# A change to a kernel

A Trainium2 kernel in raw Bass. Each change is traced through the code before it is run; then its result is given, and at the end why.

## The inputs

The reference program's inputs, by name, type and shape:

~~~text
L0_attn_hidden_states: float32 [2, 2048, 256]
L0_attn_Wq: float32 [256, 256]
L0_attn_bq: float32 [256]
L0_attn_Wk: float32 [256, 256]
L0_attn_bk: float32 [256]
L0_attn_Wv: float32 [256, 256]
L0_attn_bv: float32 [256]
L0_ffn_W_r: float32 [256, 256]
L0_ffn_W_k: float32 [256, 256]
L0_ffn_W_v: float32 [256, 256]
L0_ffn_mu_r: float32 [256]
L0_ffn_mu_k: float32 [256]
~~~

## The kernel

This version passes the check below. Parts that the changes do not touch are left out, as marked.

~~~python
import itertools
from contextlib import ExitStack
import numpy as np
import concourse.bass as bass
from concourse import mybir
F32 = mybir.dt.float32
BF16 = mybir.dt.bfloat16
ALU = mybir.AluOpType
ACT = mybir.ActivationFunctionType
AX = mybir.AxisListType
BATCH, SEQ, DIM = 2, 2048, 256
HEADS, HEAD_DIM = 16, 16
PAIRS = HEAD_DIM // 2
P = 128
CHUNKS = DIM // P
TOK = 512
HALF = SEQ // 2
BLOCKS = SEQ // TOK
TILES = SEQ // P
TPB = TOK // P
ALL_HEADS = BATCH * HEADS
LAST = ALL_HEADS - 1
A_GROUPS = BATCH * BLOCKS
PARTS = 3
BAND_GROUPS = [(a, PARTS - a) for a in range(PARTS)]
LOADS = 2 * PARTS
ROWS = sum(reps for _, reps in BAND_GROUPS) * HEAD_DIM
ROWS_M = ROWS + PARTS
VCOLS = 32
SCALE = float(HEAD_DIM) ** -0.5
EPS = 1e-5
DMA = 16
QUAD = 4
QUADS = ALL_HEADS // QUAD
QUAD_ROWS = QUAD * HEAD_DIM
QUAD_STEPS = 6
STACKS = 4
STAGES = 8
UNITS = TILES * BLOCKS
SCORE_BANKS = 3
PV_CREDIT = 2
RING_CREDIT = 2
MAX_UNITS = 2 * TILES
LEAD = 3
EARLY = 2 * LEAD
NEG_CYCLE = TILES - LEAD + 1
CTX_BUFS = 2
R_AHEAD = 2
FLIPS = 4 * 4
POOL_BLOCKS = 2
RECIP_CYCLE = 4
STAT_HEAD, STAT_CYCLE = HEADS + 1, 8
FLIP_HEAD, FLIP_CYCLES = HEADS + 8, (6, 10)
MIXED_BUFS = 3
GATE_BUFS = 3
POOL_OUT = BLOCKS
END = A_GROUPS - 1
LATE = TPB - 2
def projections():
    for b in range(BATCH):
        first = b * QUADS // BATCH
        yield from (("qk", first, n) for n in range(BLOCKS))
        if b == 0:
            yield from (("v", b, n) for n in range(TILES // 2))
        yield from (("qk", g, n) for g in range(first + 1, first + QUADS // BATCH) for n in range(BLOCKS))
        if b > 0:
            yield from (("v", b, n) for n in range(TILES // 2))
WORK = list(projections())
EARLY_V = BLOCKS + TILES // 2
BEFORE_MAXIMA = EARLY_V + 1
FIRST_ORDER = [0, 1, BLOCKS, 2, 3]
PLACE = {n: place for place, n in enumerate([*FIRST_ORDER, *range(len(FIRST_ORDER), len(WORK))])}
STORED = {(g, n): s for s, (g, n) in enumerate((g, n) for kind, g, n in WORK if kind == "qk" and g > 0)}
def period_ops(h):
    for kt in range(TILES):
        ops = []
        for u in (2 * kt + EARLY, 2 * kt + EARLY + 1):
            if u < MAX_UNITS:
                if h + 1 <= LAST:
                    ops.append(("max", h + 1, u))
                    if u == MAX_UNITS - 1:
                        ops.append(("cut", h + 1, 0))
            elif h + 2 <= LAST:
                ops.append(("max", h + 2, u - MAX_UNITS))
        if 0 < h < LAST and kt == 0:
            ops.insert(1, ("turn", h - 1, 0))
        if 0 < h < LAST and kt == RECIP_CYCLE:
            ops.append(("recip", h - 1, 0))
        if kt == STAT_CYCLE and 0 <= h - STAT_HEAD < POOL_BLOCKS * TPB:
            ops.append(("stat", h - STAT_HEAD, 0))
        flip = (h - FLIP_HEAD) * len(FLIP_CYCLES)
        if kt in FLIP_CYCLES and 0 <= flip < POOL_BLOCKS * TPB:
            ops.append(("flip", flip + FLIP_CYCLES.index(kt), 0))
        yield ops
OPENING = [("max", 0, u) for u in range(MAX_UNITS)] + [("cut", 0, 0)]
OPENING += [("max", 1, 0), ("max", 1, 1), ("neg", 0, 0)] + [("max", 1, u) for u in range(2, EARLY)]
HELD_BACK = (("max", 0, MAX_UNITS - 1), ("max", 1, 1), ("max", 1, 2), ("max", 1, 3), ("max", 1, 4))
def ring_len(ops):
    return sum(kind in ("max", "neg") for kind, _, _ in ops)
RING_BASE = [ring_len(OPENING)]
FIRST_NEG_READ = ring_len(OPENING[:OPENING.index(("neg", 0, 0)) + 1])
for _h in range(ALL_HEADS):
    RING_BASE.append(RING_BASE[_h] + sum(ring_len(_ops) for _ops in period_ops(_h)))
RING_TOTAL = RING_BASE[ALL_HEADS]
def neg_place(h):
    return NEG_CYCLE, BLOCKS - 1 if h < LAST else 0
def item(h, kt, j):
    return h * UNITS + kt * BLOCKS + j + h + (h < LAST and (kt, j) >= neg_place(h + 1))
def neg_item(h):
    return item(h - 1, *neg_place(h)) - 1
def stacked(h):
    return DMA * LOADS * (h // STACKS + 1 + (h % STACKS == 0))
def build(nc, x_tok, x_ch, w_qk, b_qk, w_v, b_v, w_rkv, mu, cos_t, sin_t, ident, ident_h, out):
    raw_d = nc.dram_tensor("qk_raw", (QUADS, P, SEQ), F32, kind="Internal").ap()
    with ExitStack() as ctx:
        def sb(name, shape, dt=F32):
            return ctx.enter_context(nc.sbuf_tensor(name, shape, dt))
        def pb(name, shape):
            return ctx.enter_context(nc.psum_tensor(name, shape, F32))
        def sem(name):
            return ctx.enter_context(nc.semaphore(name))
        v_all = sb("v_all", [P, ALL_HEADS, TILES, HEAD_DIM])
        xz = sb("xz", [P, BATCH * TILES * DIM])
        q_stack = sb("q_stack", [P, STACKS, SEQ], BF16)
        k_stack = sb("k_stack", [P, STACKS, SEQ], BF16)
# ... lines 126 to 130 left out
        id16 = sb("id16", [P, P], BF16)
        w_qk_s = sb("w_qk_s", [P, CHUNKS, QUADS // BATCH * P])
        w_v_s = sb("w_v_s", [P, CHUNKS, DIM])
        b_qk_s = sb("b_qk_s", [P, QUADS // BATCH + 1])
        b_v_s = sb("b_v_s", [P, DIM])
        w_rkv_s = sb("w_rkv_s", [P, 3, CHUNKS, DIM])
# ... lines 137 to 145 left out
        eps_s = sb("eps_s", [P, TILES])
        minus_half = sb("minus_half", [P, TILES])
        recip = sb("recip", [P, CTX_BUFS, TILES])
        stats = sb("stats", [P, BATCH * TILES, 6])
        moments = sb("moments", [P, BATCH * TILES, 2])
        rstd = sb("rstd", [P, BATCH * TILES])
        rstd2 = sb("rstd2", [P, BATCH * TILES])
        shift = sb("shift", [P, (A_GROUPS - POOL_OUT) * TPB])
        x_s = xz[:, :].rearrange("p (b c t) -> p b c t", b=BATCH, c=CHUNKS)
        z_all = xz[:, :].rearrange("p (t b d) -> p t b d", b=BATCH, d=DIM)
        stage = probs[:, :, :, :].rearrange("p g j t -> p (g j) t")
        cuts = rope[:, 0:3 * SEQ].bitcast(BF16).rearrange("p (b a t) -> p b a t", b=2, a=PARTS)
# ... lines 158 to 162 left out
        def cut(words):
            a = rope[:, taken[0]:taken[0] + words]
            taken[0] += words
            return a
# ... lines 167 to 196 left out
        w_first_in = sem("w_first_in")
        b_first_in = sem("b_first_in")
        x_first_in = sem("x_first_in")
        w_qk_in = sem("w_qk_in")
        w_v_in = sem("w_v_in")
        b_v_in = sem("b_v_in")
        tables_in = [sem(f"tables_in{i}") for i in range(BLOCKS)]
# ... lines 204 to 228 left out
        neg_ready = sem("neg_ready")
        neg_step = sem("neg_step")
        neg_cut = sem("neg_cut")
        recip_ready = sem("recip_ready")
        ctx_ready = sem("ctx_ready")
        x_tok_in = sem("x_tok_in")
        z_ready = sem("z_ready")
        c_in = sem("c_in")
        c_small = sem("c_small")
        stat_step = sem("stat_step")
        moments_ready = sem("moments_ready")
        eps_added = sem("eps_added")
        rstd_ready = sem("rstd_ready")
        rstd2_ready = sem("rstd2_ready")
        y_pool_ready = sem("y_pool_ready")
        flip_ready = sem("flip_ready")
        y_landed = [sem(f"y_landed{n}") for n in range(BLOCKS)]
        y_late_ready = sem("y_late_ready")
        y_ready = sem("y_ready")
        y_turned = sem("y_turned")
        y_ch_ready = sem("y_ch_ready")
        edge_ready = sem("edge_ready")
        prev_ready = sem("prev_ready")
        mixed_ready = sem("mixed_ready")
        r_ready = sem("r_ready")
# ... lines 254 to 267 left out
        def after(eng, signal, count):
            if count > 0:
                eng.wait_ge(signal, count)
        def half_of(i):
            return slice(i * HALF, (i + 1) * HALF)
        def block_of(n):
            return slice(n * TOK, (n + 1) * TOK)
        def z_tile(tile):
            return z_all[:, tile % TILES, tile // TILES, :]
        def z_block(n):
            t = n % BLOCKS * TPB
            return z_all[:, t:t + TPB, n // BLOCKS, :]
        @block.sync
        def _(sp):
            def load_x(n):
                b, t = n // BLOCKS, n % BLOCKS * TOK
                sp.dma_start(x_s[:, b, :, t:t + TOK], x_ch[:, :, n * TOK:(n + 1) * TOK].rearrange("c p t -> p c t"))\
                    .then_inc(x_in[n], DMA)
            def load_part(h, part, t):
# ... lines 287 to 290 left out
                for a, reps in BAND_GROUPS:
                    rows = slice(first * HEAD_DIM, (first + reps) * HEAD_DIM)
                    first += reps
                    if a == part:
                        sp.dma_start(q_stack[rows, buf, t], q[:, a:a + 1, :].broadcast_to([HEAD_DIM, reps, t.stop - t.start]))\
# ... lines 296 to 300 left out
            def load_stacks(h):
                for part in range(PARTS):
                    yield from load_part(h, part, slice(0, SEQ))
            def store_raw(n):
                _, g, t = WORK[n]
                s = STORED[g, t]
                sp.wait_ge(evacuated, n - BLOCKS + 1)
                sp.dma_start(raw_d[g, :, t * TOK:(t + 1) * TOK], stage[:, s % STAGES, :])\
                    .then_inc(stage_out[s % STAGES], DMA)
            def load_raw(g):
                for n in range(BLOCKS):
                    s = STORED[g, n]
                    sp.wait_ge(stage_out[s % STAGES], (s // STAGES + 1) * DMA)
                if g == 1:
                    sp.wait_ge(low_ready, BLOCKS)
                else:
                    sp.wait_ge(quad_ready, g - 1)
                sp.dma_start(raw, raw_d[g, :, :]).then_inc(raw_in, DMA)
                for e in range(2):
                    sp.dma_start(swapped[e::2, :], raw_d[g, 1 - e::2, :]).then_inc(raw_in, DMA)
            def load_neg(h):
                if h == 0:
                    sp.wait_ge(ring_freed, RING_CREDIT + FIRST_NEG_READ)
                else:
                    sp.wait_ge(exps_done, SCORE_BANKS + neg_item(h) + 1)
                sp.dma_start(q_stack[ROWS:ROWS_M, h % STACKS, :], neg_rows[0:PARTS * TILES, :])\
                    .then_inc(neg_in[h % STACKS], DMA)
            for c, signal in enumerate((x_first_in, x_in[0])):
                sp.dma_start(x_s[:, 0, c, 0:TOK], x_ch[c, :, 0:TOK]).then_inc(signal, DMA)
            def load_tables(n):
                t = block_of(n)
                sp.dma_start(cos_s[:, t], cos_t[:, t]).then_inc(tables_in[n], DMA)
                sp.dma_start(sin_s[:, t], sin_t[:, t]).then_inc(tables_in[n], DMA)
            load_tables(0)
            load_x(1)
            sp.dma_start(w_v_s[:, :, :], w_v.rearrange("(c p) n -> p c n", p=P)).then_inc(w_v_in, DMA)
            load_tables(1)
            for n in range(2, BLOCKS):
                load_x(n)
                load_tables(n)
            for dst, src, signal in (
                    (w_qk_s[:, :, P:], w_qk.rearrange("(c p) m -> p c m", p=P)[:, :, P:], w_qk_in),
                    (b_v_s[:, :], b_v.partition_broadcast(P), b_v_in),
                    (id32[:, :], ident, ident_in), (id16[:, :], ident_h, ident_in)):
                sp.dma_start(dst, src).then_inc(signal, DMA)
            for i in range(2):
                for part, signal in enumerate((high_ready, mid_ready, low_ready)):
                    sp.wait_ge(signal, 2 * (i + 1))
                    for _ in load_part(0, part, half_of(i)):
                        pass
            for n in range(BLOCKS, A_GROUPS):
                load_x(n)
            others = (x for h in range(1, QUAD) for x in load_stacks(h))
            for n, (kind, g, t) in enumerate(WORK):
                if kind == "qk" and g > 0:
                    store_raw(n)
                    for _ in range(2):
                        next(others, None)
                    if (g, t) == (1, BLOCKS - 1):
                        load_raw(1)
            load_neg(0)
            sp.wait_ge(evacuated, len(WORK) - BLOCKS)
            for b in range(BATCH):
                sp.dma_start(z_all[:, :, b, :], x_tok[b * SEQ:(b + 1) * SEQ, :].rearrange("(t p) d -> p t d", p=P))\
                    .then_inc(x_tok_in, DMA)
            sp.dma_start(w_rkv_s[:, :, :, :], w_rkv.rearrange("w (c p) n -> p w c n", p=P)).then_inc(c_in, DMA)
            sp.dma_start(mu_s[:, :, :], mu).then_inc(c_in, DMA)
            def land(n):
                sp.wait_ge(flip_ready, (n + 1) * TPB)
                after(sp, edge_ready, n if n > 1 else 0)
                src = flipped_y[:, n % 2, :].rearrange("p (m b t) -> p b m t", m=CHUNKS * TPB, t=VCOLS)
                dst = y_ch[:, n % 2].rearrange("p c (q a t) -> p a (c q) t", q=TPB, t=VCOLS)
                for a in range(P // VCOLS):
                    for b in range(P // VCOLS):
                        sp.dma_start(dst[b * VCOLS:(b + 1) * VCOLS, a], src[a * VCOLS:(a + 1) * VCOLS, b])\
                            .then_inc(y_landed[n], DMA)
            for h in range(LAST):
                load_neg(h + 1)
                if h % QUAD == 0 and 2 + h // QUAD < QUADS:
                    load_raw(2 + h // QUAD)
                if h + STACKS < ALL_HEADS:
# ... lines 382 to 398 left out
            for q in range(LATE, TPB):
                sp.wait_ge(last_ready, q - LATE + 1)
                sp.dma_start(out_t[:, END * TPB + q, :], z_block(END)[:, q]).then_inc(out_done, DMA)
            sp.wait_ge(out_done, DMA * (END + 1 + TPB - LATE))
        @block.tensor
        def _(pe):
            pe.sem_inc(pv_done, PV_CREDIT)
            def project(n):
# ... lines 407 to 412 left out
                if kind == "qk":
                    b, t = a * BATCH // QUADS, i * TOK
                    m = a % (QUADS // BATCH) * P
                    if n == 0:
                        pe.wait_ge(w_first_in, DMA)
                        pe.wait_ge(x_first_in, DMA)
                    else:
                        pe.wait_ge(x_in[b * BLOCKS + i], DMA)
                    if (a, i) == (1, 0):
                        pe.wait_ge(w_qk_in, DMA)
                    for c in range(CHUNKS):
                        if n == 0 and c > 0:
# ... lines 425 to 428 left out
                else:
                    if (a, i) == (0, 0):
                        pe.wait_ge(w_v_in, DMA)
                    pe.wait_ge(x_in[a * BLOCKS + i // 2], DMA)
                    for k in range(2):
# ... lines 434 to 453 left out
            def negatives(h, bank):
                pe.wait_ge(neg_cut, h + 1)
                rows = neg_cuts[:, :, :].rearrange("p a t -> p (a t)")
                for g in range(0, PARTS * TILES, VCOLS):
                    top = min(g + VCOLS, PARTS * TILES)
                    mm = pe.matmul(bank[g:top, 0:P], rows[:, g:top], id16[:, :], start=True, stop=True)
                return mm
            def ring_ops(ops, k):
                for kind, h, unit in ops:
                    if kind == "max":
                        yield from maximum(k, h, unit)
                        k += 1
                    elif kind == "neg":
                        pe.wait_ge(ring_freed, k + 1)
                        negatives(h, ring_ps[k % 2]).then_inc(ring_filled, 1)
                        k += 1
                        yield
            def pv(h, kt):
                for j in range(BLOCKS):
                    pe.wait_ge(exps_done, SCORE_BANKS + item(h, kt, j) + 1)
                    mm = pe.matmul(pv_ps[j * VCOLS:(j + 1) * VCOLS, :], v_aug[:, h % 2, kt, :],
                                   probs[:, kt % 2, j, :], start=kt == 0, stop=kt == TILES - 1,
                                   skip_group_check=True)
                mm.then_inc(pv_done, 1)
            def turn(n):
                pe.wait_ge(y_ready, n - BLOCKS + 1)
                if n == BLOCKS:
                    pe.wait_ge(gate_ready, R_AHEAD)
                after(pe, y_ch_ready, n - BLOCKS)
                for c in range(CHUNKS):
                    for q in range(TPB):
                        mm = pe.transpose(turn_ps[:, c * TOK + q * P:c * TOK + (q + 1) * P],
                                          y_blk[n][:, q, c * P:(c + 1) * P], id32[:, :])
                mm.then_inc(y_turned, 1)
# ... lines 488 to 502 left out
            def period(h):
# ... lines 504 to 534 left out
                if h == LAST:
                    for _ in first_r:
                        pass
            def pv_before(h, kt):
                if kt > 0:
                    if kt == 1:
                        if h == 0:
                            pe.wait_ge(evacuated, len(WORK) - BLOCKS)
                        pe.wait_ge(v_aug_ready, h + 1)
                        after(pe, pv_turned, h)
                    pv(h, kt - 1)
                elif h > 0:
                    pv(h - 1, TILES - 1)
# ... lines 548 to 581 left out
            def project_key(n):
                pe.wait_ge(mixed_ready, n + 1)
                if n == END - 1:
                    pe.wait_ge(y_ch_ready, BLOCKS)
                elif n == END:
                    pe.wait_ge(relu_ready, CHUNKS * (n - 1))
                else:
# ... lines 589 to 594 left out
            def last_value():
                pe.wait_ge(key_ready, END + 1)
                for q in range(TPB):
                    if q % (TPB - 1) == 0:
                        pe.wait_ge(gated_ready, 2 * END - 1 + (q > 0))
                    for c in range(CHUNKS):
                        mm = pe.matmul(last_value_ps[q][:, 0:DIM], key_act[:, END % 2, c, q * P:(q + 1) * P],
                                       w_rkv_s[:, 2, c, :], start=c == 0, stop=c == CHUNKS - 1)
                    mm.then_inc(kv_ready, 1)
            project_key(0)
            for n in range(END - 2):
                if BLOCKS <= n + R_AHEAD + 1 < A_GROUPS:
                    turn(n + R_AHEAD + 1)
                for _ in project_r(n + R_AHEAD, P):
                    pass
                value(n)
                project_key(n + 1)
            for n in (END - 2, END - 1):
                project_key(n + 1)
                value(n)
            for _ in project_r(END, P):
                pass
            last_value()
        @block.scalar
        def _(act):
            act.dma_start(w_qk_s[:, :, 0:P], w_qk.rearrange("(c p) m -> p c m", p=P)[:, :, 0:P]).then_inc(w_first_in, DMA)
            act.dma_start(b_qk_s[:, :], b_qk).then_inc(b_first_in, DMA)
            act.wait_ge(b_first_in, DMA)
            def take(n):
                kind, a, i = WORK[n]
                bank = banks[n]
                act.wait_ge(projected, PLACE[n] + 1)
                if kind == "v":
                    dst = v_all[:, a * HEADS:(a + 1) * HEADS, 2 * i:2 * i + 2, :].rearrange("p h t d -> p t h d")
                    ins = act.copy(dst, bank.rearrange("p (t h d) -> p t h d", t=2, d=HEAD_DIM))
                else:
                    q = a % (QUADS // BATCH)
                    s = STORED[a, i]
                    after(act, stage_out[s % STAGES], s // STAGES * DMA)
                    dst = stage[:, s % STAGES, :]
                    ins = act.activation(dst, bank, ACT.Identity, bias=b_qk_s[:, q:q + 1])
                ins.then_inc(evacuated, 1)
            def cut_high(n):
                t = block_of(n)
                act.wait_ge(rot_ready, n + 1)
                act.activation(cuts[:, 0, 0, t], raw[:, t], ACT.Copy).then_inc(high_ready, 1)
            def cut_mid(n):
                t = block_of(n)
                act.wait_ge(rest_ready, n + 1)
                act.activation(cuts[:, 0, 1, t], raw[:, t], ACT.Copy).then_inc(mid_ready, 1)
# ... lines 645 to 662 left out
            def period(h):
                for kt in range(TILES):
                    act.wait_ge(pv_done, h * TILES + kt + 1)
                    for j in range(BLOCKS):
                        if h < LAST and (kt, j) == neg_place(h + 1):
                            copy_neg(h + 1)
                        n = item(h, kt, j)
                        act.wait_ge(scores_ready, n + 1)
                        act.activation(probs[:, kt % 2, j, :], score_ps[n % SCORE_BANKS][:, :], ACT.Exp,
                                       scale=SCALE).then_inc(exps_done, 1)
            def copy_neg(h):
                n = neg_item(h)
                act.wait_ge(scores_ready, n + 1)
                act.wait_ge(neg_in[(h - 1) % STACKS], ((h - 1) // STACKS + 1) * DMA)
                act.copy(neg_rows[0:PARTS * TILES, :], score_ps[n % SCORE_BANKS][0:PARTS * TILES, 0:P])\
                    .then_inc(exps_done, 1)
            for h in range(ALL_HEADS):
                period(h)
            def take_turned(n):
                act.wait_ge(y_turned, n - BLOCKS + 1)
                act.wait_ge(edge_ready, n)
                for c in range(CHUNKS):
                    ins = act.copy(y_ch[:, n % 2, c, :], turn_ps[:, c * TOK:(c + 1) * TOK])
                ins.then_inc(y_ch_ready, 1)
                act.wait_ge(y_ch_ready, n - BLOCKS + 1)
                act.wait_ge(mixed_ready, n)
                for w in range(2):
                    for c in range(CHUNKS):
                        ins = act.mul(prev_part[:, w, c, 1:], y_ch[:, n % 2, c, 0:TOK - 1], mu_c[:, w, c:c + 1])
                ins.then_inc(prev_ready, 1)
            def sigmoid(n):
                act.wait_ge(r_ready, n + 1)
                after(act, gated_ready, 2 * (n - GATE_BUFS + 1))
                act.activation(gate[:, n % GATE_BUFS].rearrange("p t d -> p (t d)"), r_ps[n][:, :], ACT.Sigmoid)\
                    .then_inc(gate_ready, 1)
            def last_sigmoid(half):
                t = slice(2 * half, 2 * half + 2)
                act.wait_ge(r_ready, END + half + 1)
                act.activation(gate[:, END % GATE_BUFS, t].rearrange("p t d -> p (t d)"),
                               r_ps[END][:, half * TOK:(half + 1) * TOK], ACT.Sigmoid).then_inc(gate_ready, 1)
            def take_key(n):
                act.wait_ge(k_ready, n + 1)
                after(act, key_ready, n)
                for c, o in enumerate(key_ps[n]):
                    act.activation(relu[:, c, :], o, ACT.Relu).then_inc(relu_ready, 1)
                after(act, kv_ready, 2 * (n - 1))
                for c in range(CHUNKS):
                    act.wait_ge(relu_ready, CHUNKS * n + c + 1)
                    ins = act.activation(key_act[:, n % 2, c, :], relu[:, c, :], ACT.Square)
                ins.then_inc(key_ready, 1)
            def finish_tiles(n, count):
                act.wait_ge(shift_ready, n - POOL_OUT + 1)
                first, column = n * TPB, (n - POOL_OUT) * TPB
                for q in range(count):
                    act.activation(z_tile(first + q), z_tile(first + q), ACT.Identity,
                                   bias=shift[:, column + q:column + q + 1],
                                   scale=rstd2[:, first + q:first + q + 1]).then_inc(act_out, 1)
            act.wait_ge(c_small, 1)
            act.wait_ge(ones_set, 2)
            for landed in y_landed:
                act.wait_ge(landed, FLIPS * DMA)
            for n in range(R_AHEAD):
                sigmoid(n)
            take_key(0)
            for n in range(A_GROUPS - 1):
                if BLOCKS <= n + R_AHEAD + 1 < A_GROUPS:
                    take_turned(n + R_AHEAD + 1)
                if n + R_AHEAD < END:
                    sigmoid(n + R_AHEAD)
                take_key(n + 1)
                if n > POOL_OUT:
                    finish_tiles(n - 1, TPB)
            for half in range(2):
                last_sigmoid(half)
            finish_tiles(END - 1, TPB)
            finish_tiles(END, LATE)
            act.wait_ge(act_out, (END - POOL_OUT) * TPB + LATE)
            act.dma_start(out.rearrange("(t p) d -> p t d", p=P)[:, END * TPB:END * TPB + LATE, :], z_block(END)[:, 0:LATE])\
                .then_inc(out_done, DMA)
        @block.gpsimd
        def _(pool):
            pool.memset(k_stack[ROWS:ROWS_M, :, :], 1.0).then_inc(ones_set, 1)
            pool.wait_ge(ones_set, 1)
            pool.memset(zeros[:, :], 0.0)
            pool.memset(eps_s[:, :], EPS)
            pool.memset(minus_half[:, :], -0.5)
            pool.memset(v_aug[:, :, :, HEAD_DIM + 1:VCOLS], 0.0)
            pool.memset(v_aug[:, :, :, HEAD_DIM:HEAD_DIM + 1], 1.0).then_inc(ones_set, 1)
            pool.wait_ge(ones_set, 2)
            def lay_v(h):
                if h > 1:
                    pool.wait_ge(pv_done, PV_CREDIT + (h - 1) * TILES)
                d = h % HEADS * HEAD_DIM
                pool.tensor_tensor(v_aug[:, h % 2, :, 0:HEAD_DIM], v_all[:, h],
                                   b_v_s[:, d:d + HEAD_DIM].unsqueeze(1).broadcast_to([P, TILES, HEAD_DIM]), ALU.add)\
                    .then_inc(v_aug_ready, 1)
            def cut_maxima(h):
                pool.wait_ge(neg_ready, h + 1)
                pool.tensor_tensor(neg_cuts[:, 0, :], neg_max[:, :], zeros[:, :], ALU.add).then_inc(neg_step, 1)
                pool.wait_ge(neg_step, h * 3 + 1)
                pool.tensor_tensor(neg_rest[:, :], neg_max[:, :], neg_cuts[:, 0, :], ALU.subtract).then_inc(neg_step, 1)
                pool.wait_ge(neg_step, h * 3 + 2)
                pool.tensor_tensor(neg_cuts[:, 1, :], neg_rest[:, :], zeros[:, :], ALU.add).then_inc(neg_step, 1)
                pool.wait_ge(neg_step, h * 3 + 3)
                pool.tensor_tensor(neg_cuts[:, 2, :], neg_rest[:, :], neg_cuts[:, 1, :], ALU.subtract)\
                    .then_inc(neg_cut, 1)
            def add_context(h):
                pool.wait_ge(recip_ready, h + 1)
                after(pool, z_ready, h)
                pool.tensor_tensor(ctx_part[:, :, :], ctx_turn[:, h % CTX_BUFS, :, 0:HEAD_DIM],
                                   recip[:, h % CTX_BUFS].unsqueeze(2).broadcast_to([P, TILES, HEAD_DIM]), ALU.mult)\
                    .then_inc(ctx_ready, 1)
                pool.wait_ge(ctx_ready, h + 1)
                z = z_heads[:, :, h, :]
                pool.tensor_tensor(z, z, ctx_part[:, :, :], ALU.add).then_inc(z_ready, 1)
            def turn_quad(g):
                pool.wait_ge(raw_in, 3 * g * DMA)
                pool.tensor_tensor(raw, raw, cos_s, ALU.mult).then_inc(quad_step, 1)
                pool.tensor_tensor(swapped, swapped, sin_s, ALU.mult).then_inc(quad_step, 1)
            def cut_quad_high(g):
                base = (g - 1) * QUAD_STEPS
                pool.wait_ge(quad_step, base + 2)
                pool.tensor_tensor(raw, raw, swapped, ALU.add).then_inc(quad_step, 1)
                if g > 1:
                    for b in range(STACKS):
                        pool.wait_ge(stack_in[b], stacked((g - 2) * QUAD + b))
                pool.wait_ge(quad_step, base + 3)
                pool.tensor_copy(cuts[:, g % 2, 0, :], raw).then_inc(quad_step, 1)
            def cut_quad_mid(g):
                base = (g - 1) * QUAD_STEPS
                pool.wait_ge(quad_step, base + 4)
                pool.tensor_tensor(raw, raw, cuts[:, g % 2, 0, :], ALU.subtract).then_inc(quad_step, 1)
                pool.wait_ge(quad_step, base + 5)
                pool.tensor_copy(cuts[:, g % 2, 1, :], raw).then_inc(quad_step, 1)
            def cut_quad_low(g):
                pool.wait_ge(quad_step, g * QUAD_STEPS)
                pool.tensor_tensor(cuts[:, g % 2, 2, :], raw, cuts[:, g % 2, 1, :], ALU.subtract).then_inc(quad_ready, 1)
            eps_count = [0]
            def inverse(dst, lo, hi, count, signal):
                pool.wait_ge(moments_ready, count)
                pool.tensor_tensor(dst[:, lo:hi], moments[:, lo:hi, 1], eps_s[:, 0:hi - lo], ALU.add).then_inc(eps_added, 1)
                eps_count[0] += 1
                pool.wait_ge(eps_added, eps_count[0])
                pool.tensor_tensor(dst[:, lo:hi], dst[:, lo:hi], minus_half[:, 0:hi - lo], ALU.pow).then_inc(signal, 1)
            def normalise(n):
                pool.wait_ge(rstd_ready, n + 1)
                for q in range(TPB):
                    tile = n * TPB + q
                    ins = pool.tensor_scalar(y_blk[n][:, q, :], z_tile(tile), moments[:, tile, 0:1],
                                             rstd[:, tile:tile + 1], ALU.subtract, ALU.mult)
                ins.then_inc(y_pool_ready, 1)
# ... lines 814 to 824 left out
            pool.wait_ge(evacuated, len(WORK) - BLOCKS)
            pool.wait_ge(x_tok_in, BATCH * DMA)
            z_heads = z_all.rearrange("p t b (h d) -> p t (b h) d", d=HEAD_DIM)
            cut_maxima(1)
            for h in range(ALL_HEADS - 2):
# ... lines 830 to 840 left out
                add_context(h)
                for n in range(POOL_BLOCKS):
                    if h == STAT_HEAD + (n + 1) * TPB - 1:
                        inverse(rstd, n * TPB, (n + 1) * TPB, (n + 1) * TPB, rstd_ready)
                        normalise(n)
                if h + 2 < LAST:
                    cut_maxima(h + 2)
            add_context(LAST - 1)
            for n in range(POOL_BLOCKS, BLOCKS):
                inverse(rstd, n * TPB, (n + 1) * TPB, (n + 1) * TPB, rstd_ready)
            add_context(LAST)
            for n in range(BLOCKS, A_GROUPS):
                inverse(rstd, n * TPB, (n + 1) * TPB, (n + 1) * TPB, rstd_ready)
            def invert_out(lo, hi):
                inverse(rstd2, lo, hi, BATCH * TILES + hi, rstd2_ready)
            for n in range(POOL_OUT):
                invert_out(n * TPB, (n + 1) * TPB)
                pool.wait_ge(rstd2_ready, n + 1)
                for tile in range(n * TPB, (n + 1) * TPB):
                    ins = pool.tensor_scalar(z_tile(tile), z_tile(tile), moments[:, tile, 0:1],
                                             rstd2[:, tile:tile + 1], ALU.subtract, ALU.mult)
                ins.then_inc(out_ready, 1)
            for n in range(POOL_OUT, END):
                invert_out(n * TPB, (n + 1) * TPB)
            for q in range(TPB - 1):
                pool.wait_ge(gated_ready, 2 * END + q + 1)
                pool.tensor_tensor(z_tile(END * TPB + q), gated[:, q], y_blk[END][:, q], ALU.add).then_inc(last_added, 1)
            for lo, hi in ((0, LATE), (LATE, 3), (3, 4)):
                invert_out(END * TPB + lo, END * TPB + hi)
        @block.vector
        def _(dve):
            def turn_block(n):
                t, bank = block_of(n), banks[n]
                dve.wait_ge(projected, PLACE[n] + 1)
                dve.stream_shuffle(swapped[:, t], bank, [lane ^ 1 for lane in range(32)]).then_inc(swap_ready, 1)
                if n == 0:
                    dve.wait_ge(b_first_in, DMA)
                dve.wait_ge(tables_in[n], 2 * DMA)
                dve.scalar_tensor_tensor(raw[:, t], bank, b_qk_s[:, 0:1], cos_s[:, t], ALU.add, ALU.mult)\
                    .then_inc(quad0_taken, 1)
                dve.wait_ge(swap_ready, n + 1)
                dve.scalar_tensor_tensor(swapped[:, t], swapped[:, t], b_qk_s[:, QUADS // BATCH:], sin_s[:, t],
                                         ALU.add, ALU.mult).then_inc(products, 1)
                dve.wait_ge(quad0_taken, n + 1)
                dve.wait_ge(products, n + 1)
                dve.tensor_tensor(raw[:, t], raw[:, t], swapped[:, t], ALU.add).then_inc(rot_ready, 1)
            def cut_rest(n):
                t = block_of(n)
                dve.wait_ge(high_ready, n + 1)
                dve.tensor_tensor(raw[:, t], raw[:, t], cuts[:, 0, 0, t], ALU.subtract).then_inc(rest_ready, 1)
            def cut_low(n):
                t = block_of(n)
                dve.wait_ge(mid_ready, n + 1)
                dve.tensor_tensor(cuts[:, 0, 2, t], raw[:, t], cuts[:, 0, 1, t], ALU.subtract).then_inc(low_ready, 1)
# ... lines 895 to 907 left out
            def ring_reads(ops, k):
                for kind, h, unit in ops:
                    if kind == "cut":
                        dve.wait_ge(ring_freed, RING_CREDIT + k)
                        dve.tensor_reduce(neg_max[:, :], tile_max[:, h % 2], AX.X, ALU.max, negate=True)\
                            .then_inc(neg_ready, 1)
                        if h == LAST:
                            cut_last()
                    elif kind == "turn":
                        turn_context(h)
                    elif kind == "recip":
                        invert_sums(h)
                    elif kind == "stat":
                        dve.wait_ge(z_ready, HEADS)
                        tile_stats([h])
                    elif kind == "flip":
                        if h % TPB == 0:
                            dve.wait_ge(y_pool_ready, h // TPB + 1)
                            dve.wait_ge(quad_ready, QUADS - 1)
                        flip(h // TPB, h % TPB)
                    else:
                        slot = ring_ps[k % 2]
                        dve.wait_ge(ring_filled, k + 1)
                        k += 1
                        if kind == "max":
                            if unit == 0:
                                after(dve, neg_ready, h - 1)
# ... lines 935 to 939 left out
            def cut_last():
                dve.wait_ge(neg_ready, LAST + 1)
                dve.wait_ge(neg_cut, LAST)
                dve.tensor_tensor(neg_cuts[:, 0, :], neg_max[:, :], zeros[:, :], ALU.add).then_inc(neg_step, 1)
                dve.wait_ge(neg_step, LAST * 3 + 1)
                dve.tensor_tensor(neg_rest[:, :], neg_max[:, :], neg_cuts[:, 0, :], ALU.subtract).then_inc(neg_step, 1)
                dve.wait_ge(neg_step, LAST * 3 + 2)
                dve.tensor_tensor(neg_cuts[:, 1, :], neg_rest[:, :], zeros[:, :], ALU.add).then_inc(neg_step, 1)
                dve.wait_ge(neg_step, LAST * 3 + 3)
                dve.tensor_tensor(neg_cuts[:, 2, :], neg_rest[:, :], neg_cuts[:, 1, :], ALU.subtract)\
                    .then_inc(neg_cut, 1)
            def turn_context(h):
                dve.wait_ge(pv_done, PV_CREDIT + (h + 1) * TILES)
                after(dve, ctx_ready, h - CTX_BUFS + 1)
                dve.transpose(ctx_turn[:, h % CTX_BUFS].rearrange("p c v -> p (c v)"), pv_ps[:, :]).then_inc(pv_turned, 1)
            def invert_sums(h):
                dve.wait_ge(pv_turned, h + 1)
                dve.reciprocal(recip[:, h % CTX_BUFS], ctx_turn[:, h % CTX_BUFS, :, HEAD_DIM]).then_inc(recip_ready, 1)
            stat_count = [0]
            def tile_stats(tiles):
                base = stat_count[0]
                stat_count[0] += len(tiles)
                for n, tile in enumerate([*tiles, None]):
                    if tile is not None:
                        dve.bn_stats(stats[:, tile, :], z_tile(tile)).then_inc(stat_step, 1)
                    if n:
                        dve.wait_ge(stat_step, base + n)
                        dve.bn_aggr(moments[:, tiles[n - 1], :], stats[:, tiles[n - 1], :]).then_inc(moments_ready, 1)
            def normalise(n):
                dve.wait_ge(rstd_ready, n + 1)
                for q in range(TPB):
                    tile = n * TPB + q
                    ins = dve.tensor_scalar(y_blk[n][:, q, :], z_tile(tile), moments[:, tile, 0:1],
                                            rstd[:, tile:tile + 1], ALU.subtract, ALU.mult)
                ins.then_inc(y_ready if n >= BLOCKS else y_late_ready, 1)
            def flip(n, q):
                turned = flipped_y[:, n % 2, :].rearrange("p (c q d) -> p q c d", c=CHUNKS, q=TPB)
                dve.transpose(turned[:, q], y_blk[n][:, q, :].rearrange("p (c d) -> p c d", c=CHUNKS))\
                    .then_inc(flip_ready, 1)
            def flip_block(n):
                dve.wait_ge(y_late_ready, n - POOL_BLOCKS + 1)
                dve.wait_ge(y_landed[n - 2], FLIPS * DMA)
                for q in range(TPB):
                    flip(n, q)
            def before_tokens(n):
                dve.wait_ge(y_landed[n], FLIPS * DMA)
                after(dve, mixed_ready, n)
                for w in range(2):
                    for c in range(CHUNKS):
                        ins = dve.tensor_scalar(prev_part[:, w, c, 1:], y_ch[:, n % 2, c, 0:TOK - 1], mu_c[:, w, c:c + 1],
                                                None, ALU.mult)
                ins.then_inc(prev_ready, 1)
            def edge(n):
                after(dve, mixed_ready, n)
                if n % BLOCKS == 0:
                    dve.memset(prev_part[:, :, :, 0], 0.0).then_inc(edge_ready, 1)
                else:
                    last_token = y_ch[:, (n + 1) % 2, :, TOK - 1].unsqueeze(1).broadcast_to([P, 2, CHUNKS])
                    dve.tensor_tensor(prev_part[:, :, :, 0], mu_c[:, :, :], last_token, ALU.mult).then_inc(edge_ready, 1)
            def mix(n):
                dve.wait_ge(prev_ready, n + 1)
                dve.wait_ge(edge_ready, n + 1)
                after(dve, k_ready, n - MIXED_BUFS + 1)
                for w in range(2):
                    for c in range(CHUNKS):
                        ins = dve.scalar_tensor_tensor(mixed[:, n % MIXED_BUFS, w, c, :], y_ch[:, n % 2, c, :],
                                                       mu_s[:, w, c:c + 1], prev_part[:, w, c, :],
                                                       ALU.mult, ALU.add)
                ins.then_inc(mixed_ready, 1)
                if n + 1 < A_GROUPS:
                    edge(n + 1)
            def finish(n, half):
                t = slice(2 * half, 2 * half + 2)
                dve.wait_ge(kv_ready, 2 * n + half + 1)
                dve.wait_ge(gate_ready, n + 1)
                dve.tensor_tensor(gated[:, t].rearrange("p t d -> p (t d)"), value_ps[half][:, :],
                                  gate[:, n % GATE_BUFS, t].rearrange("p t d -> p (t d)"), ALU.mult).then_inc(gated_ready, 1)
                dve.wait_ge(gated_ready, 2 * n + half + 1)
                dve.tensor_tensor(z_block(n)[:, t], gated[:, t], y_blk[n][:, t], ALU.add).then_inc(z2_ready, 1)
            def block_stats(n, half):
                dve.wait_ge(z2_ready, 2 * n + half + 1)
                tile_stats(range(n * TPB + 2 * half, n * TPB + 2 * half + 2))
            def shift_out(lo, hi, inverted):
                dve.wait_ge(rstd2_ready, inverted)
                column = lo - POOL_OUT * TPB
                dve.scalar_tensor_tensor(shift[:, column:column + hi - lo], moments[:, lo:hi, 0], -1.0, rstd2[:, lo:hi],
                                         ALU.mult, ALU.mult).then_inc(shift_ready, 1)
            def normalise_out(lo, hi, inverted):
                dve.wait_ge(rstd2_ready, inverted)
                for tile in range(lo, hi):
                    ins = dve.tensor_scalar(z_tile(tile), z_tile(tile), moments[:, tile, 0:1],
                                            rstd2[:, tile:tile + 1], ALU.subtract, ALU.mult)
                ins.then_inc(last_ready, 1)
            def period(h):
                k = RING_BASE[h]
                for ops in period_ops(h):
                    ring_reads(ops, k)
                    k += ring_len(ops)
# ... lines 1038 to 1040 left out
            dve.wait_ge(c_in, 2 * DMA)
            dve.tensor_scalar(mu_c[:, :, :], mu_s[:, :, :], -1.0, 1.0, ALU.mult, ALU.add).then_inc(c_small, 1)
            period(LAST)
            dve.wait_ge(c_small, 1)
# ... lines 1045 to 1060 left out
            dve.wait_ge(z_ready, ALL_HEADS)
            tile_stats(range(TILES, TILES + 2 * TPB))
            normalise(BLOCKS)
            mix(BLOCKS - 1)
            normalise(BLOCKS + 1)
            for n in range(A_GROUPS - 1):
                for half in range(2):
                    finish(n, half)
                if n == 0:
                    tile_stats(range(TILES + 2 * TPB, BATCH * TILES))
                if BLOCKS + n < A_GROUPS:
                    mix(BLOCKS + n)
                for half in range(2):
                    block_stats(n, half)
                if n >= POOL_OUT:
                    shift_out(n * TPB, (n + 1) * TPB, n + 1)
                if BLOCKS + 2 + n < A_GROUPS:
                    normalise(BLOCKS + 2 + n)
            def gate_tile(q):
                dve.wait_ge(kv_ready, 2 * END + q + 1)
                dve.wait_ge(gate_ready, END + 1 + q // 2)
                dve.tensor_tensor(gated[:, q], last_value_ps[q][:, 0:DIM],
                                  gate[:, END % GATE_BUFS, q], ALU.mult).then_inc(gated_ready, 1)
            first = END * TPB
            gate_tile(0)
            gate_tile(1)
            dve.wait_ge(last_added, 1)
            tile_stats([first])
            gate_tile(2)
            dve.wait_ge(last_added, 2)
            tile_stats([first + 1])
            gate_tile(3)
            dve.wait_ge(gated_ready, 2 * END + TPB)
            dve.tensor_tensor(z_tile(first + 3), gated[:, 3], y_blk[END][:, 3], ALU.add).then_inc(z2_ready, 1)
            dve.wait_ge(last_added, 3)
            tile_stats([first + 2])
            shift_out(first, first + LATE, END + 1)
            dve.wait_ge(z2_ready, 2 * END + 1)
            tile_stats([first + 3])
            normalise_out(first + 2, first + 3, END + 2)
            normalise_out(first + 3, first + 4, END + 3)
def rotary_tables():
    inv = np.power(np.float32(10000.0), np.float32(-2.0) * np.arange(PAIRS, dtype=np.float32) / np.float32(HEAD_DIM))
    ang = np.arange(SEQ, dtype=np.float32)[None, :] * inv.astype(np.float32)[:, None]
    cos, sin = np.cos(ang).astype(np.float32), np.sin(ang).astype(np.float32)
    return (np.tile(np.repeat(cos, 2, axis=0), (P // HEAD_DIM, 1)),
            np.tile(np.stack([-sin, sin], axis=1).reshape(HEAD_DIM, SEQ), (P // HEAD_DIM, 1)))
def kernel(**inputs):
    import concourse.bacc as bacc
    from concourse.bass_utils import run_bass_kernel_spmd
    import ml_dtypes
    x = np.asarray(inputs["L0_attn_hidden_states"]).reshape(BATCH * SEQ, DIM)
    wq, wk, wv = (np.asarray(inputs[f"L0_attn_W{n}"]) for n in "qkv")
    bq, bk, bv = (np.asarray(inputs[f"L0_attn_b{n}"]) for n in "qkv")
    quads = [np.arange(q * QUAD_ROWS, (q + 1) * QUAD_ROWS) for q in range(DIM // QUAD_ROWS)]
    cos_t, sin_t = rotary_tables()
    arrays = {
        "x_tok": x,
        "x_ch": np.ascontiguousarray(x.T).reshape(CHUNKS, P, BATCH * SEQ),
        "w_qk": np.concatenate([w[:, q] for q in quads for w in (wq, wk)], axis=1),
        "b_qk": np.stack([np.concatenate([bq[q], bk[q]]) for q in [*quads, quads[0] ^ 1]], axis=1),
        "w_v": wv,
        "b_v": bv,
        "w_rkv": np.stack([np.asarray(inputs[f"L0_ffn_W_{n}"]).T for n in "rkv"]),
        "mu": np.stack([np.asarray(inputs[f"L0_ffn_mu_{n}"]).reshape(CHUNKS, P) for n in "rk"]).transpose(2, 0, 1),
        "cos_t": cos_t,
        "sin_t": sin_t,
        "ident": np.eye(P, dtype=np.float32),
        "ident_h": np.eye(P, dtype=ml_dtypes.bfloat16),
    }
    arrays = {n: np.ascontiguousarray(a) for n, a in arrays.items()}
    nc = bacc.Bacc("TRN2", target_bir_lowering=False, num_devices=1)
    args = [nc.dram_tensor(n, a.shape, mybir.dt.from_np(a.dtype), kind="ExternalInput").ap()
            for n, a in arrays.items()]
    out = nc.dram_tensor("out", (BATCH * SEQ, DIM), F32, kind="ExternalOutput").ap()
    build(nc, *args, out)
    r = run_bass_kernel_spmd(nc, [arrays], core_ids=[0])
    return r.results[0]["out"].reshape(BATCH, SEQ, DIM)
~~~

## The check

Each version is built for the chip and then run in the instruction-level simulator with its race detector on. The run must end, and the outputs must be finite and agree with the reference within bounds. A version can fail by a data race, a semaphore race, a deadlock, NaN or inf, wrong values, a read of memory that it has not written, or a refusal by the build. The simulator fills memory that was never written with NaN and refuses most reads of bytes that still belong to an earlier tile. The race detector takes semaphore waits and drains, with what follows from them, as order. Queue order serves between TensorE's matmuls and transposes, except in the row-tile case below; on another engine it does not order a compute instruction's write after an earlier compute instruction's read, whatever the distance. It also counts as data races, when nothing orders them, two engines on one PSUM bank and 32-partition quadrant, reads included; two matmuls from different row tiles of one tiling mode into one bank and quadrant; and two Pool instructions in which different Q7 cores both read or both write the same 16 partitions, the cores being counted from each operand's start partition. A wait on an engine's compute instruction covers its earlier compute instructions. Most reads of SBUF or PSUM bytes last written under another tensor's name are refused, padding included.

## Change 1, to the kernel above

~~~diff
--- before.py
+++ after.py
@@ -49,7 +49,7 @@
 FLIPS = 4 * 4
 POOL_BLOCKS = 2
 RECIP_CYCLE = 4
-STAT_HEAD, STAT_CYCLE = HEADS + 1, 8
+STAT_HEAD, STAT_CYCLE, AGGR_CYCLE = HEADS + 1, 7, 9
 FLIP_HEAD, FLIP_CYCLES = HEADS + 8, (6, 10)
 MIXED_BUFS = 3
 GATE_BUFS = 3
@@ -68,7 +68,7 @@
 WORK = list(projections())
 EARLY_V = BLOCKS + TILES // 2
 BEFORE_MAXIMA = EARLY_V + 1
-FIRST_ORDER = [0, 1, BLOCKS, 2, 3]
+FIRST_ORDER = [0, BLOCKS, 1, BLOCKS + 1, 2, 3]
 PLACE = {n: place for place, n in enumerate([*FIRST_ORDER, *range(len(FIRST_ORDER), len(WORK))])}
 STORED = {(g, n): s for s, (g, n) in enumerate((g, n) for kind, g, n in WORK if kind == "qk" and g > 0)}
 def period_ops(h):
@@ -87,10 +87,12 @@
         if 0 < h < LAST and kt == RECIP_CYCLE:
             ops.append(("recip", h - 1, 0))
         if kt == STAT_CYCLE and 0 <= h - STAT_HEAD < POOL_BLOCKS * TPB:
-            ops.append(("stat", h - STAT_HEAD, 0))
+            ops.insert(1, ("stat", h - STAT_HEAD, 0))
+        if kt == AGGR_CYCLE and 0 <= h - STAT_HEAD < POOL_BLOCKS * TPB:
+            ops.insert(1, ("aggr", h - STAT_HEAD, 0))
         flip = (h - FLIP_HEAD) * len(FLIP_CYCLES)
         if kt in FLIP_CYCLES and 0 <= flip < POOL_BLOCKS * TPB:
-            ops.append(("flip", flip + FLIP_CYCLES.index(kt), 0))
+            ops.insert(1, ("flip", flip + FLIP_CYCLES.index(kt), 0))
         yield ops
 OPENING = [("max", 0, u) for u in range(MAX_UNITS)] + [("cut", 0, 0)]
 OPENING += [("max", 1, 0), ("max", 1, 1), ("neg", 0, 0)] + [("max", 1, u) for u in range(2, EARLY)]
@@ -110,7 +112,7 @@
     return item(h - 1, *neg_place(h)) - 1
 def stacked(h):
     return DMA * LOADS * (h // STACKS + 1 + (h % STACKS == 0))
-def build(nc, x_tok, x_ch, w_qk, b_qk, w_v, b_v, w_rkv, mu, cos_t, sin_t, ident, ident_h, out):
+def build(nc, x_tok, x_ch, w_first, w_qk, b_qk, w_v, b_v, w_rkv, mu, cos_t, sin_t, ident, ident_h, out):
     raw_d = nc.dram_tensor("qk_raw", (QUADS, P, SEQ), F32, kind="Internal").ap()
     with ExitStack() as ctx:
         def sb(name, shape, dt=F32):
@@ -332,14 +334,15 @@
                 sp.dma_start(cos_s[:, t], cos_t[:, t]).then_inc(tables_in[n], DMA)
                 sp.dma_start(sin_s[:, t], sin_t[:, t]).then_inc(tables_in[n], DMA)
             load_tables(0)
+            sp.dma_start(b_qk_s[:, :], b_qk).then_inc(b_first_in, DMA)
+            sp.dma_start(w_v_s[:, :, :], w_v.rearrange("(c p) n -> p c n", p=P)).then_inc(w_v_in, DMA)
             load_x(1)
-            sp.dma_start(w_v_s[:, :, :], w_v.rearrange("(c p) n -> p c n", p=P)).then_inc(w_v_in, DMA)
             load_tables(1)
             for n in range(2, BLOCKS):
                 load_x(n)
                 load_tables(n)
             for dst, src, signal in (
-                    (w_qk_s[:, :, P:], w_qk.rearrange("(c p) m -> p c m", p=P)[:, :, P:], w_qk_in),
+                    (w_qk_s[:, :, P:], w_qk.rearrange("(c p) m -> p c m", p=P), w_qk_in),
                     (b_v_s[:, :], b_v.partition_broadcast(P), b_v_in),
                     (id32[:, :], ident, ident_in), (id16[:, :], ident_h, ident_in)):
                 sp.dma_start(dst, src).then_inc(signal, DMA)
@@ -617,8 +620,7 @@
             last_value()
         @block.scalar
         def _(act):
-            act.dma_start(w_qk_s[:, :, 0:P], w_qk.rearrange("(c p) m -> p c m", p=P)[:, :, 0:P]).then_inc(w_first_in, DMA)
-            act.dma_start(b_qk_s[:, :], b_qk).then_inc(b_first_in, DMA)
+            act.dma_start(w_qk_s[:, :, 0:P], w_first).then_inc(w_first_in, DMA)
             act.wait_ge(b_first_in, DMA)
             def take(n):
                 kind, a, i = WORK[n]
@@ -706,6 +708,9 @@
                 for c, o in enumerate(key_ps[n]):
                     act.activation(relu[:, c, :], o, ACT.Relu).then_inc(relu_ready, 1)
                 after(act, kv_ready, 2 * (n - 1))
+                if n < 2:
+                    act.wait_ge(y_landed[n], FLIPS * DMA)
+                    act.wait_ge(y_landed[n + 2], FLIPS * DMA)
                 for c in range(CHUNKS):
                     act.wait_ge(relu_ready, CHUNKS * n + c + 1)
                     ins = act.activation(key_act[:, n % 2, c, :], relu[:, c, :], ACT.Square)
@@ -719,8 +724,6 @@
                                    scale=rstd2[:, first + q:first + q + 1]).then_inc(act_out, 1)
             act.wait_ge(c_small, 1)
             act.wait_ge(ones_set, 2)
-            for landed in y_landed:
-                act.wait_ge(landed, FLIPS * DMA)
             for n in range(R_AHEAD):
                 sigmoid(n)
             take_key(0)
@@ -865,8 +868,11 @@
             for q in range(TPB - 1):
                 pool.wait_ge(gated_ready, 2 * END + q + 1)
                 pool.tensor_tensor(z_tile(END * TPB + q), gated[:, q], y_blk[END][:, q], ALU.add).then_inc(last_added, 1)
-            for lo, hi in ((0, LATE), (LATE, 3), (3, 4)):
+            for lo, hi in ((0, LATE), (LATE, 3)):
                 invert_out(END * TPB + lo, END * TPB + hi)
+            tile = A_GROUPS * TPB - 1
+            pool.wait_ge(eps_added, eps_count[0] + 1)
+            pool.tensor_tensor(rstd2[:, tile:], rstd2[:, tile:], minus_half[:, 0:1], ALU.pow).then_inc(rstd2_ready, 1)
         @block.vector
         def _(dve):
             def turn_block(n):
@@ -919,7 +925,10 @@
                         invert_sums(h)
                     elif kind == "stat":
                         dve.wait_ge(z_ready, HEADS)
-                        tile_stats([h])
+                        dve.bn_stats(stats[:, h, :], z_tile(h)).then_inc(stat_step, 1)
+                    elif kind == "aggr":
+                        dve.wait_ge(stat_step, h + 1)
+                        dve.bn_aggr(moments[:, h, :], stats[:, h, :]).then_inc(moments_ready, 1)
                     elif kind == "flip":
                         if h % TPB == 0:
                             dve.wait_ge(y_pool_ready, h // TPB + 1)
@@ -955,7 +964,7 @@
             def invert_sums(h):
                 dve.wait_ge(pv_turned, h + 1)
                 dve.reciprocal(recip[:, h % CTX_BUFS], ctx_turn[:, h % CTX_BUFS, :, HEAD_DIM]).then_inc(recip_ready, 1)
-            stat_count = [0]
+            stat_count = [POOL_BLOCKS * TPB]
             def tile_stats(tiles):
                 base = stat_count[0]
                 stat_count[0] += len(tiles)
@@ -1097,6 +1106,8 @@
             shift_out(first, first + LATE, END + 1)
             dve.wait_ge(z2_ready, 2 * END + 1)
             tile_stats([first + 3])
+            dve.wait_ge(moments_ready, 2 * BATCH * TILES)
+            dve.tensor_scalar(rstd2[:, first + 3:], moments[:, first + 3:, 1], EPS, None, ALU.add).then_inc(eps_added, 1)
             normalise_out(first + 2, first + 3, END + 2)
             normalise_out(first + 3, first + 4, END + 3)
 def rotary_tables():
@@ -1117,7 +1128,8 @@
     arrays = {
         "x_tok": x,
         "x_ch": np.ascontiguousarray(x.T).reshape(CHUNKS, P, BATCH * SEQ),
-        "w_qk": np.concatenate([w[:, q] for q in quads for w in (wq, wk)], axis=1),
+        "w_first": np.concatenate([wq[:, quads[0]], wk[:, quads[0]]], axis=1).reshape(CHUNKS, P, P).transpose(1, 0, 2),
+        "w_qk": np.concatenate([w[:, q] for q in quads[1:] for w in (wq, wk)], axis=1),
         "b_qk": np.stack([np.concatenate([bq[q], bk[q]]) for q in [*quads, quads[0] ^ 1]], axis=1),
         "w_v": wv,
         "b_v": bv,
~~~

### Trace

1. The hunks, in order.
- Constants: STAT_CYCLE goes from 8 to 7, and AGGR_CYCLE = 9 is new.
- FIRST_ORDER becomes [0, 4, 1, 5, 2, 3], which changes PLACE and the counts waited on `projected`.
- `period_ops`: stat, aggr and flip are inserted at index 1.
- `build` takes `w_first`.
- SP loads b_qk, and loads w_v before `load_x(1)`; `w_qk` loses its first 128 columns.
- ACT loads `w_first` and no longer loads b_qk.
- `take_key` gains `y_landed` waits for n < 2, and the loop over all `y_landed` is removed.
- Pool's last `invert_out(31, 32)` is split: a DVE `tensor_scalar` increments `eps_added`, then a Pool pow follows.
- DVE ring: "stat" does only bn_stats, "aggr" does bn_aggr; `stat_count` starts at 8.
- Host arrays: `w_first` is new and `w_qk` uses quads[1:].

2. Does FIRST_ORDER still name every item once? BLOCKS = 4, so the list covers 0 to 5 and `range(6, ...)` follows. PLACE is 0→0, 4→1, 1→2, 5→3, 2→4, 3→5. ACT takes 4 and 5 at `projected` 2 and 4; DVE turns 0 to 3 at 1, 3, 5, 6. Item 5 is v (0,1), needing x_in[0] and w_v; w_v was already waited for by item 4, which precedes it on PE. The bank credit of `project` and the loop over the order are left out, so no guess is made there.

3. Weights: concat gives (256, 128), reshape (2, 128, 128), transpose (128, 2, 128), which is the shape of `w_qk_s[:, :, 0:P]`. Row c·128+p lands at [p, c], as before. The rest is 3·128 = 384 columns into `w_qk_s[:, :, P:]`, which is 512−128 = 384. Argument order follows the dict: x_tok, x_ch, w_first, w_qk. `w_first_in` and `w_qk_in` still guard the uses.

4. b_qk now comes from SP. ACT keeps `act.wait_ge(b_first_in, DMA)` and DVE waits for it at n == 0; one DMA makes the full 16. Both readers are covered.

5. Ring order: at kt 6, 7, 9 and 10 the period has two max ops (u = 18/19, 20/21, 24/25, 26/27, all below 32), so insert(1) puts the new op between them. `ring_len` counts only max and neg, so `k` agrees on PE and DVE; printed `ring_ops` ignores other kinds. Stat for tile 0 is in period 17 kt 7, waiting z_ready 16. That needs head 15's reciprocal from period 16 kt 4, already issued. No cycle appears there.

6. Counts of the split statistics: tile h's bn_stats raises `stat_step` to h+1 and "aggr" waits for h+1 at kt 9. Tiles 0 to 7 give 8, and `stat_count = [POOL_BLOCKS * TPB]` = 8. Later `tile_stats` calls therefore wait from base 8. `moments_ready` reaches 4 in period 20 and 8 in period 24, as `inverse` wants. Flip 0 in period 24 kt 6 waits y_pool_ready 1, whose chain ends at head 20's add_context, long before. Flip 4 in period 26 needs Pool's loop 24, which needs the reciprocal from period 25 kt 4. Good.

7. The removed `y_landed` loop: which ACT writes relied on it? `flipped_y` is [P, 2, 1024] by its use, and `key_act` is [P, 2, 2, 512], the same extent; the new waits pair half n with landings n and n+2, that half's readers. The allocation lines are left out, so whether gate or relu also overlap is not shown. Landings 0 and 1 in half 0/1 are followed by 2 and 3, and each count is FLIPS·DMA = 256 from 16 DMAs. The old code waited for all four before `sigmoid(0)`, so no landing needs ACT's later work; the later waits cannot close a cycle. `take_turned(4)` writes `y_ch` half 0 only after edge_ready 4, hence after mix(2), which follows landing 2. That access closes on the edge wait.

8. The split inverse: who increments `eps_added`, and which waits can see it? Pool's calls of `inverse` number 8 for rstd, then 4 + 3 for rstd2, then (28, 30) and (30, 31): 17 in all. The last of these does its add, then `pool.wait_ge(eps_added, 17)`. The final Pool wait is `eps_count[0] + 1` = 18.

9. DVE's new add runs after `dve.wait_ge(moments_ready, 2 * BATCH * TILES)`, which is 64, and increments the same semaphore. What does DVE know of Pool by then? Its last such wait is `shift_out(first, first + LATE, END + 1)`, rstd2_ready 8: 4 + 3 + 1, which is Pool's pow for tiles 28 and 29. That comes before Pool's add for tile 30. `normalise_out(first + 2, first + 3, END + 2)`, the wait for 9, stands after the new add.

10. Does any other line order them? Pool's add for tile 30 waits `moments_ready` 63. That orders it after DVE's bn_aggr of tile 30, and DVE then goes on to tile 31's statistics freely. z2_ready, stat_step and moments_ready are DVE's own; last_added 3 precedes these inverses. So with `eps_added` at 16, the DVE increment can make 17 while Pool's add to `rstd2[:, 30:31]` is unfinished. Pool's pow would then read it too early.

11. The opposite case, Pool first, gives the intended values and is likelier in time. The order is still not enforced: Pool's wait for 17 can be met by either engine's increment. By contrast `neg_step`, shared by Pool and DVE, is guarded by `dve.wait_ge(neg_cut, LAST)`.

12. Other checks of the new operation: `rstd2[:, 31:]` is [P, 1], and moments column 31 is written after bn_aggr 64. Pool's pow for 31 waits 18, which needs both engines. The Trainium skill says of engines that they synchronise only through semaphores, so no queue order between Pool and DVE helps.

13. Weighing: the weight, ring and landing changes close on printed lines apart from omitted aliases. The shared `eps_added` leaves Pool's wait for 17 open to DVE's unordered increment in every build. The forecast is a semaphore race; the resulting early read of tile 30's rstd2 could instead be reported as a data race.

Verdict before the run: it fails with a semaphore race (chance of passing: 6 in 100).

### Result

The version failed with a semaphore race.

~~~text
SemaphoreRace: DVE (I-33856) increments semaphore 167:eps_added from 17 to 18 and is not ordered after Pool (I-31026)'s wait for it >= 17, which can be met by Pool (I-31024) (incremented it to 17) and also by this update: on hardware the wait may pass after either.
~~~

## Trying a fix

Steps 8 to 11 found it: Pool's wait for 17 is `eps_count[0]` in the call for tile 30, Pool I-31024 is that call's add, and DVE I-33856 is the new `tensor_scalar`. The DVE increment needs its own semaphore, which keeps DVE free of Pool's pow.

~~~diff
--- before.py
+++ after.py
@@ -241,4 +241,5 @@
         moments_ready = sem("moments_ready")
         eps_added = sem("eps_added")
+        last_eps_added = sem("last_eps_added")
         rstd_ready = sem("rstd_ready")
         rstd2_ready = sem("rstd2_ready")
@@ -872,5 +873,5 @@
                 invert_out(END * TPB + lo, END * TPB + hi)
             tile = A_GROUPS * TPB - 1
-            pool.wait_ge(eps_added, eps_count[0] + 1)
+            pool.wait_ge(last_eps_added, 1)
             pool.tensor_tensor(rstd2[:, tile:], rstd2[:, tile:], minus_half[:, 0:1], ALU.pow).then_inc(rstd2_ready, 1)
         @block.vector
@@ -1108,5 +1109,5 @@
             tile_stats([first + 3])
             dve.wait_ge(moments_ready, 2 * BATCH * TILES)
-            dve.tensor_scalar(rstd2[:, first + 3:], moments[:, first + 3:, 1], EPS, None, ALU.add).then_inc(eps_added, 1)
+            dve.tensor_scalar(rstd2[:, first + 3:], moments[:, first + 3:, 1], EPS, None, ALU.add).then_inc(last_eps_added, 1)
             normalise_out(first + 2, first + 3, END + 2)
             normalise_out(first + 3, first + 4, END + 3)
~~~

`eps_added` is then raised by Pool alone and ends at 17, while the last pow waits for the only increment of `last_eps_added`. Tiles 30 and 31 use different columns of `rstd2`. Pool's last two pows both raise `rstd2_ready` with no wait between them on each other, as successive Pool adds already do on `last_added`. One more semaphore is needed, and the number 167 likely leaves room. A hidden fault in the omitted aliases is the main remaining risk. Chance of passing: 88 in 100.

The patched version passed the check.

The run passed, so the order the detector missed is no longer needed, though the patched version was not run on a chip. The patch cures the fault: Pool alone raises `eps_added`, and DVE's add still need not wait for Pool's pow. It gives up only one more semaphore. That the number 167 leaves room rested on left-out lines, as did the risk named in the aliases. No other printed place needs mending.

## Why change 1 failed

The rule is in the message: unordered increments must not be able to meet one wait in each other's place. Before the change Pool alone raised `eps_added`, which protected these lines. Whether a chip gives a bad value is unclear (not run): add and pow follow on the same cores, and the Trainium skill's page "GPSIMD Engine Reference" counts a write complete once it has landed in SBUF, and a wait that DVE's increment meets early does not establish that.

The trace in hindsight. Steps 8 to 10 decided it, and their counts and orders hold, but step 10's last sentence, that the pow "would then read it too early", says more than the message shows: it might. Step 11's "likelier in time" was a guess, though the simulated run had that order. Steps 2 and 7 rested partly on omitted lines: the bank credit and order in `project`, and what else the removed `y_landed` loop protected. The patched version keeps those edits and passes, so in the simulator they cause no failure. Step 13's possible data race was not the report; the repair closes the early wait it would need.

To carry over. When work that signals one semaphore is split between two engines, check for each wait on it that the count cannot be reached without the other engine's increment, or that this increment is ordered after the wait or after the increments that the wait counts. That the final total is right is not enough.
